# A change to a kernel

A Trainium2 kernel in raw Bass. Each change is traced through the code before it is run; then its result is given, and at the end why.

## The inputs

The reference program's inputs, by name, type and shape:

~~~text
x: float32 [4, 1024, 1024]
fside_BxSxS_0: float32 [4, 1024, 1024]
cond_512: float32 [4, 256]
L0_cond_w: float32 [1024]
L0_cond_u: float32 [1024]
L0_ffn_weight: float32 [1024, 1024]
L0_ffn_bias: float32 [1024]
~~~

## The kernel

This version passes the check below. Parts that the changes do not touch are left out, as marked.

~~~python
from contextlib import ExitStack
import concourse.bass as bass
from concourse import mybir
from concourse.alu_op_type import AluOpType as ALU
P = 128
F32 = mybir.dt.float32
F16 = mybir.dt.float16
BF16 = mybir.dt.bfloat16
ACT = mybir.ActivationFunctionType
AX = mybir.AxisListType
E30 = 10686474581524.463
CAP = 30.0
DEN_MIN = 1e-8
LN_BIAS = 2.0 ** -60
S_MIN = 2.0 ** -40
HI_SCALE = 2.0 ** -2
LO_GAIN = 2.0 ** 7
SIGN = 1.0
TINY = 2.0 ** -126
TINY_GAIN = 2.0 ** 24
SEED = 2
def bi_wkv_binary_ffn(nc, x, k, cond, w, u, weight, bias, out):
    B, T, C = x.shape
    CT = C // P
    TT = T // P
    H = 512
    NH = T // H
    TH = H // P
    N = B * CT
    LAG = CT + 1
    TD = cond.shape[1]
    LAST = N - CT
    NO = 4
    SOON = N - 6
    NX = 3
    NV = 3
    PLAIN = range(TT // 2, TT)
    assert T == C and NH == 2 and CT == 8 and N == 32
    MORE = {9: 0, 10: 2, 11: 5, 12: 7, 13: 9, 17: 19, 18: 21, 19: 23, 20: 26, 21: 28, 22: 30, 23: 32}
    def made(n):
        return 0 if n < LAG else MORE.get(n, 2 * (n - LAG + 1))
    def cleared(n):
        if n < LAG:
            return 0
        return made(n) if made(n) == made(n - 1) else made(n) - 1
    copied = {u - 1: n for n in range(LAST - 1) for u in range(cleared(n - 1), cleared(n))}
    STORED = {11: 23, 12: 24, 13: 24, 14: 25, 15: 25, 16: 26, 17: 26, 18: 27, 19: 28, 20: 28, 21: 29, 22: 29, 23: 30}
# ... lines 48 to 54 left out
    def summed(n):
        return [m for m in range(LAST) if added[m] == n]
    def hurried(n):
        return 2 <= n < LAST and n % 3 == 1
    def split(n):
        return hurried(n) or 2 <= n <= CT
    def ends(n):
        return range(2 * (n // 3 - 1), 2 * (n // 3)) if n % 3 == 0 and 3 <= n <= LAG else range(0)
    def put_off(n):
        return 0 < n < CT and n % 3 == 0
    def tile_of(a, n):
        return a.rearrange("b (q p) (c f) -> b c p q f", p=P, f=P)[n // CT, n % CT]
    with ExitStack() as ctx:
        def sb(name, shape, dt=F32):
            return ctx.enter_context(nc.sbuf_tensor(name, shape, dt))
        def ps(name, shape, dt=F32):
            return ctx.enter_context(nc.psum_tensor(name, shape, dt))
        def sem(name):
            return ctx.enter_context(nc.semaphore(name))
        k_nat = [sb(f"k_nat{p}", [P, TT, P]) for p in range(2)]
        x_nat = [sb(f"x_nat{p}", [P, TT, P]) for p in range(NX)]
        terms = sb("terms", [P, 2 + NV, T])
# ... lines 77 to 90 left out
        junk = o_nat[2][:, :, :].rearrange("p q f -> p (q f)")
        park = [acts[:, 0, 2 * q:2 * q + 2, :].rearrange("p i t -> p (i t)").bitcast(F32) for q in range(TH)]
        parks = acts[:, 0, 0:CT, :].rearrange("p i t -> p (i t)").bitcast(F32).rearrange("p (q c) -> p q c", q=TH)
        ident = sb("ident", [P, P])
        rows = x_end[0:3 * CT, 0, 0:P]
        wub = sb("wub", [P, 3 * CT])
        cond4 = x_end[0:B, 1, 0:TD]
        csum = sb("csum", [B, 1])
        ecs = sb("ecs", [P, B])
        tf1 = sb("tf1", [P, B])
# ... lines 101 to 104 left out
        eew = sb("eew", [P, CT])
        dec = sb("dec", [P, N])
        onem = sb("onem", [P, N])
        scl = sb("scl", [P, N])
# ... lines 109 to 120 left out
        sT = ps("sT", [P, T])
        prod = ps("prod", [P, NH, H])
        yT = ps("yT", [P, TH, P])
        cols = ps("cols", [P, H])
        cols_ps = cols[:, 0:2 * N].rearrange("p (a n) -> p a n", a=2)
        dec_ps, back_ps = cols_ps[:, 0, :], cols_ps[:, 1, :]
        wT = prod[:, :, :].rearrange("p h (c f) -> p (h c) f", f=P)
        x_turned = prod[:, :, :].rearrange("p h f -> p (h f)")
        wub_ps = yT[:, :, :].rearrange("p q f -> p (q f)")[:, 0:3 * CT]
        csum_ps = prod[:, 1, 0:B]
        s_par, s_cond, s_id, s_rows, s_wub, s_csum, s_every, s_ew, s_eew, s_ecs, s_const, s_ucol, s_dve, s_osc, s_gain, s_decays, s_iscl = (
            sem(a) for a in ("s_par", "s_cond", "s_id", "s_rows", "s_wub", "s_csum", "s_every", "s_ew", "s_eew", "s_ecs",
                             "s_const", "s_ucol", "s_dve", "s_osc", "s_gain", "s_decays", "s_iscl"))
        k_in, w_in, num_in = ([sem(f"{a}{p}") for p in range(2)] for a in ("k_in", "w_in", "num_in"))
        x_in = [sem(f"x_in{p}") for p in range(NX)]
        k_first = [sem(f"k_first{i}") for i in range(NH)]
        s_head, s_scl, s_lscl, s_capped = (sem(a) for a in ("s_head", "s_scl", "s_lscl", "s_capped"))
        o_out = [sem(f"o_out{p}") for p in range(NO)]
# ... lines 139 to 142 left out
        s_tail, s_plain = sem("s_tail"), sem("s_plain")
        num_last = [sem(f"num_last{i}") for i in range(NH)]
        s_soon = [sem(f"s_soon{i}") for i in range(N - SOON)]
        st = {a: sem("d_" + a) for a in (
            "kT", "below", "expE", "expU", "sig", "sT", "clamp", "val", "own", "Fd", "Fn", "starts", "yd", "yn", "den",
            "ln", "rec", "chk", "two", "inv", "gate", "base", "hi", "hib", "lo",
            "prod", "ev", "yT", "yc", "abs", "sgn", "wT", "xT", "rawT", "orow", "orow_sb", "early", "early_ev", "early_yT", "early_sb", "soon", "nat", "joined", "scaled",
            "last_half", "last_yn", "prior_up", "prior_down", "res", "prior_hi", "prior_hib", "prior_lo", "last_den", "last_ln", "last_rec", "last_chk", "last_inv", "last_gate",
            "last_base", "last_hi", "last_hib", "last_lo")}
        def seed(eng, *steps):
            for a in steps:
                eng.sem_inc(st[a], SEED)
        def done(eng, a, n):
            eng.wait_ge(st[a], n + 1 + SEED)
        def k_landed(eng, n):
            eng.wait_ge(k_in[n % 2], (n - 1 if n % 2 else n - 2) * 8 + 16)
        def landed(eng, sems, n, p):
            eng.wait_ge(sems[p], (n - p) * 8 + 16)
        def x_landed(eng, n):
            eng.wait_ge(x_in[n % NX], n // NX * 16 + 16)
        def flags(n):
            return dict(wt=int(n < CT), nxt=int(n + 1 < N), nxt3=int(n + 3 < N),
                        mid=int(1 <= n), low=int(2 <= n), late=int(LAG <= n))
        def run(step):
            for n in range(N):
                step(n, n % 2, **flags(n))
        yT_flat = yT[:, :, :].rearrange("p q f -> p (q f)")
        bank = [kT[:, 0:H], kT[:, H:T], prod[:, 0, :], yT_flat, prod[:, 1, :], cols[:, :], sT[:, H:T], sT[:, 0:H]]
        park_bank = 2 * [prod[:, 0, :], prod[:, 1, :], sT[:, 0:H], sT[:, H:T]]
        LATE = [9, 8, 11, 10, 13, 12, 15]
        tails = [bank[TT - 2][:, 0:H // 2], bank[3][:, 0:H // 2]]
        def made_in(u):
            if u == 4 * CT:
                return yT_flat
            return sT[:, u % 2 * H:(u % 2 + 1) * H] if u > 4 * CT and u // 2 % 2 else prod[:, u % 2, :]
        def parked(i):
            return CT - 4 + i // TH
        def time_half(i):
            return slice(H, T) if i == 0 else slice(0, H)
        def x_of(n):
            return x_end[:, n - SOON, :].rearrange("p (q f) -> p q f", q=TT) if n >= SOON else x_nat[n % NX][:, :, :]
        def x_flat(n):
            return x_end[:, n - SOON, :] if n >= SOON else x_nat[n % NX][:, :, :].rearrange("p q f -> p (q f)")
        def o_tail(j):
            if 3 <= j < TT - 2:
                return x_end[:, j - 3, :]
            if j == TT - 1:
                return x_end[:, 3, :]
            a = x_nat[(j + 2) % NX] if j < 3 else k_nat[0]
            return a[:, :, :].rearrange("p q f -> p (q f)")
        def rows_of(j):
            q = (j + TT // 2) % TT
            return slice(q * P, (q + 1) * P)
        def natural(a, j):
            return a[B - 1, rows_of(j), :]
        block = ctx.enter_context(nc.Block())
        @block.sync
        def _(sp):
            for i, a in enumerate((w, u, bias)):
                sp.dma_start(x_end[i * CT:(i + 1) * CT, 0, 0:P], a.rearrange("(c p) -> c p", p=P)).then_inc(s_par, 16)
            sp.dma_start(cond4, cond).then_inc(s_cond, 16)
            sp.wait_ge(s_par, 48)
            sp.wait_ge(s_cond, 16)
            sp.dma_start(k_nat[1][:, :, :], tile_of(k, 1)).then_inc(k_in[1], 16)
            def load_x(n):
                sp.dma_start(x_nat[n % NX][:, :, :], tile_of(x, n)).then_inc(x_in[n % NX], 16)
            def load_tail(j):
                sp.wait_ge(b_in[j], 16)
                sp.dma_start(o_tail(j), natural(out, j)).then_inc(t_in[j], 16)
            def fill(b, q):
                t = slice(q * P, (q + 1) * P)
                sp.dma_start(out[b, t, :], x[b, t, :]).then_inc(x_out[b], 16)
            def fill_last(j):
                sp.dma_start(natural(out, j), natural(x, j)).then_inc(t_out[j], 16)
            load_x(0)
            load_x(1)
            def step(n, p, wt, nxt, nxt3, mid, low, late):
                if wt:
                    done(sp, "wT", n - 2)
                    done(sp, "abs", n - 2)
                    sp.dma_start(w_nat[p][:, :], weight.rearrange("(o p) i -> o p i", p=P)[n])\
                      .then_inc(w_in[p], 16)
                if n == 0:
                    load_x(2)
                if mid and n + 2 < SOON:
                    done(sp, "sT", n - 1)
                    load_x(n + 2)
                if nxt3:
                    done(sp, "kT", n + 1)
                    sp.dma_start(k_nat[1 - p][:, :, :], tile_of(k, n + 3)).then_inc(k_in[1 - p], 16)
                if 1 <= n < 7:
                    sp.dma_start(x_of(SOON + n - 1), tile_of(x, SOON + n - 1)).then_inc(s_soon[n - 1], 16)
                if n == N - 3:
                    done(sp, "gate", SOON + 1)
                    load_tail(4)
                if n == N - 2:
                    done(sp, "gate", SOON + 2)
                    load_tail(5)
                    done(sp, "kT", N - 2)
                    load_tail(6)
                if n == N - 1:
                    done(sp, "gate", SOON + 3)
                    load_tail(7)
                if 1 <= n <= 3 * TT:
                    fill((n - 1) // TT, (n - 1) % TT)
                if 1 <= n <= TT:
                    fill_last(n - 1)
            run(step)
            for j in PLAIN[:-1]:
                done(sp, "res", 2 * j + 1)
                sp.dma_start(natural(out, j), o_tail(j)).then_inc(s_plain, 16)
            for i, (lo, hi) in enumerate(((H, C), (0, H // 2), (H // 2, H))):
                done(sp, "res", 2 * TT - 2 + i)
                sp.dma_start(natural(out, TT - 1)[:, lo:hi], o_tail(TT - 1)[:, lo:hi]).then_inc(s_plain, 16)
            sp.wait_ge(s_plain, 16 * len(PLAIN) + 32)
            for p in range(NO):
                sp.wait_ge(o_out[p], 16 * len(range(p, LAST, NO)))
            sp.wait_ge(s_tail, 16 * (TT - len(PLAIN)))
        @block.gpsimd
        def _(pool):
            seed(pool, "chk", "inv", "base", "lo")
            pool.memset(ident[:, :], 1.0).then_inc(s_id, 1)
            pool.wait_ge(s_id, 1)
            pool.affine_select(out=ident[:, :], in_=ident[:, :], compare_op=ALU.is_equal, fill=0.0, base=0,
                               pattern=[[-1, P]], channel_multiplier=1).then_inc(s_id, 1)
            pool.wait_ge(s_dve, 2)
            pool.tensor_scalar(gain[:, :], tf[:, :], 0.2 / HI_SCALE / (C * SIGN), 0.8 / HI_SCALE / (C * SIGN),
                               ALU.mult, ALU.add).then_inc(s_gain, 1)
# ... lines 271 to 277 left out
            def low_half(n, p):
                done(pool, "hib", n)
                pool.tensor_tensor(acts[:, 1, n % (2 * CT), :], wkv[p][:, :], rec[p][:, :], ALU.subtract)\
                    .then_inc(st["lo"], 1)
            def low_part(n, p, t):
                done(pool, "hib", n)
                return pool.tensor_tensor(acts[:, 1, n % (2 * CT), t], wkv[p][:, t], rec[p][:, t], ALU.subtract)
            def biases(j):
                pool.wait_ge(t_out[j], 16)
                pool.dma_start(natural(out, j), bias.unsqueeze(0).to_broadcast([P, C]), accum_op=ALU.add)\
                    .then_inc(b_in[j], 16)
            def store(m):
                done(pool, "yc", 2 * m + 1)
                pool.wait_ge(x_out[m // CT], 16 * TT)
                pool.dma_start(tile_of(out, m), o_nat[m % NO][:, :, :], accum_op=ALU.add)\
                    .then_inc(o_out[m % NO], 16)
            def last_num(i):
                t = time_half(i)
                pool.dma_start(ekv[(N - 1) % NV][:, t], own[1][:, t], accum_op=ALU.add).then_inc(num_last[i], 16)
            def base(n):
                done(pool, "gate", n)
                landed(pool, num_in, n, n % 2)
                pool.tensor_tensor(wkv[n % 2][:, :], wkv[n % 2][:, :], ekv[n % NV], ALU.mult).then_inc(st["base"], 1)
            def step(n, p, wt, nxt, nxt3, mid, low, late):
                W, R = wkv[1 - p][:, :], rec[1 - p][:, :]
                ready = summed(n)
                if low:
                    base(n - 2)
                if n <= LAST:
                    for m in ready[0:1]:
                        store(m)
                    ready = ready[1:]
                if 3 <= n < TT + 3:
                    biases(n - 3)
                if mid:
                    done(pool, "rec", n - 1)
                    done(pool, "lo", n - 3)
                    pool.tensor_tensor(W, euk[1 - p][:, :], R, ALU.mult).then_inc(st["chk"], 1)
                if split(n):
                    low_part(n - 2, p, slice(0, H))
                elif low:
                    low_half(n - 2, p)
                if mid:
                    done(pool, "two", n - 1)
                    pool.tensor_tensor(W, W, R, ALU.mult).then_inc(st["inv"], 1)
                if n == N - 1:
                    pool.wait_ge(st["last_yn"], 1)
                    last_num(0)
                    done(pool, "gate", n - 1)
                    landed(pool, num_in, n - 1, 1 - p)
                    pool.tensor_tensor(W[:, H:T], W[:, H:T], ekv[(n - 1) % NV][:, H:T], ALU.mult)\
                        .then_inc(st["prior_up"], 1)
                    pool.wait_ge(st["last_yn"], 2)
                    last_num(1)
                    return
                done(pool, "yn", n)
                pool.dma_start(ekv[n % NV], own[p][:, :], accum_op=ALU.add).then_inc(num_in[p], 16)
                if split(n):
                    done(pool, "den", n)
                    low_part(n - 2, p, slice(H, T)).then_inc(st["lo"], 1)
                for m in ready:
                    store(m)
            run(step)
            def join(j):
                pool.wait_ge(t_in[j], 16)
                pool.tensor_tensor(o_tail(j), o_tail(j), park[j - PLAIN[0]], ALU.add).then_inc(st["joined"], 1)
            def add_tail(j):
                done(pool, "res", 2 * j + 1)
                pool.wait_ge(b_in[j], 16)
                pool.dma_start(natural(out, j), o_tail(j), accum_op=ALU.add).then_inc(s_tail, 16)
# ... lines 348 to 358 left out
        def _(pe):
            seed(pe, "kT", "sT", "prod", "yT", "wT")
            def turn(dst, src, what, one):
                for q in range(src):
                    ins = pe.transpose(dst(q), what(q), one)
                return ins
            def k_turn(n, p):
                k_landed(pe, n)
                done(pe, "own", n - 1)
                turn(lambda q: kT[:, q * P:(q + 1) * P], TT, lambda q: k_nat[p][:, q, :],
                     ident[:, :]).then_inc(st["kT"], 1)
            def x_turn(i):
                pe.wait_ge(s_soon[i], 16)
                pe.wait_ge(st["soon"], i)
                turn(lambda q: x_turned[:, q * P:(q + 1) * P], TT, lambda q: x_of(SOON + i)[:, q, :],
                     ident[:, :]).then_inc(st["xT"], 1)
            def s_turn(n):
                done(pe, "sig", n if n < LAST - 1 else SOON - 1)
                done(pe, "gate", n - 1)
                turn(lambda q: sT[:, q * P:(q + 1) * P], TT, lambda q: x_of(n)[:, q, :],
                     ident[:, :]).then_inc(st["sT"], 1)
            def raw_turn(n):
                x_landed(pe, n)
                done(pe, "gate", LAST - 2)
                done(pe, "sig", n - 1)
                turn(lambda q: sT[:, q * P:(q + 1) * P], TT, lambda q: x_of(n)[:, q, :],
                     ident[:, :]).then_inc(st["rawT"], 1)
            def product(u, tiles):
                m, h = u // 2, u % 2
                for c in tiles:
                    for part, view in enumerate((sgn[:, :, :], sgn[:, :, :].bitcast(BF16))):
                        ins = pe.matmul(made_in(u), view[:, c, m % CT * P:m % CT * P + P],
                                        acts[:, part, m // CT % 2 * CT + c, h * H:(h + 1) * H],
                                        start=(part == 0 and c == 0), stop=(part == 1 and c == CT - 1))
                return ins
            def part(u, lo, hi):
                done(pe, "lo", u // (2 * CT) * CT + hi - 1)
                product(u, range(lo, hi))
            def rest(u):
                done(pe, "lo", u // (2 * CT) * CT + CT - 1)
                product(u, range(CT - 1, CT)).then_inc(st["prod"], 1)
            def unit(u):
                done(pe, "lo", u // (2 * CT) * CT + CT - 1)
                done(pe, "ev", u - 2 if u < 4 * CT else u - 4)
                product(u, range(CT)).then_inc(st["prod"], 1)
            def turned(u):
                if 0 <= u < 2 * LAST:
                    done(pe, "ev", u)
                    done(pe, "yc", u - 1)
                    turn(lambda q: yT[:, q, :], TH,
                         lambda q: y_fm[u // 2 % 2][:, u % 2 * H + q * P:u % 2 * H + (q + 1) * P],
                         ident[:, :]).then_inc(st["yT"], 1)
            def begun(i, lo, hi):
                done(pe, "lo", LAST + hi - 1)
                for c in range(lo, hi):
                    for part, view in enumerate((sgn[:, :, :], sgn[:, :, :].bitcast(BF16))):
                        ins = pe.matmul(park_bank[i], view[:, c, i * P:i * P + P],
                                        acts[:, part, LAST // CT % 2 * CT + c, 0:H],
                                        start=(part == 0 and c == 0), stop=(part == 1 and c == parked(i) - 1))
                if hi == parked(i):
                    ins.then_inc(st["early"], 1)
            def early_turn(i):
                pe.wait_ge(st["early_ev"], i + 1)
                done(pe, "yc", 47)
                pe.wait_ge(st["early_sb"], i)
                turn(lambda q: yT[:, q, :], TH,
                     lambda q: y_fm[i // 2 % 2][:, i % 2 * H + q * P:i % 2 * H + (q + 1) * P],
                     ident[:, :]).then_inc(st["early_yT"], 1)
            def across(v, dst, tiles, begin, end):
                for c in tiles:
                    for part, view in enumerate((sgn[:, :, :], sgn[:, :, :].bitcast(BF16))):
                        ins = pe.matmul(dst, acts[:, part, LAST // CT % 2 * CT + c, rows_of(v // 2)],
                                        view[:, c, v % 2 * H:(v % 2 + 1) * H],
                                        start=(begin and part == 0 and c == tiles[0]),
                                        stop=(end and part == 1 and c == tiles[-1]))
                return ins
            pe.wait_ge(s_id, 2)
            pe.wait_ge(s_par, 48)
            pe.transpose(wub_ps, rows, ident[0:3 * CT, 0:3 * CT]).then_inc(s_rows, 1)
            pe.wait_ge(s_csum, 1)
            pe.matmul(csum_ps, csum[:, 0:1].to_broadcast([B, P]), ident[0:B, 0:B], start=True, stop=True)\
              .then_inc(s_every, 1)
            for i in range(NH):
                pe.wait_ge(k_first[i], 16)
                for q in range(i * TH, (i + 1) * TH):
                    ins = pe.transpose(kT[:, q * P:(q + 1) * P], k_nat[0][:, q, :], ident[:, :])
                ins.then_inc(s_head if i == 0 else st["kT"], 1)
            def step(n, p, wt, nxt, nxt3, mid, low, late):
                if n == LAST:
                    raw_turn(LAST)
                    turned(4 * CT - 1)
                    k_turn(n + 1, 1 - p)
                    part(4 * CT + 1, 0, CT - 2)
                    raw_turn(LAST + 1)
                    done(pe, "ev", 4 * CT - 2)
                    part(4 * CT + 4, 0, CT - 2)
                    s_turn(LAST - 1)
                    done(pe, "yc", 4 * CT - 1)
                    part(4 * CT, 0, CT - 2)
                    for u in (4 * CT + 1, 4 * CT + 4, 4 * CT):
                        part(u, CT - 2, CT - 1)
                if n == LAST + 1:
                    done(pe, "gate", LAST - 1)
                    part(4 * CT + 2, 0, CT - 1)
                    k_turn(n + 1, 1 - p)
                    part(4 * CT + 3, 0, CT - 1)
                    rest(4 * CT)
                    rest(4 * CT + 1)
                    rest(4 * CT + 2)
                    turned(4 * CT)
                    rest(4 * CT + 3)
                    rest(4 * CT + 4)
                    turned(4 * CT + 1)
                    unit(4 * CT + 5)
                if n == LAST + 2:
                    turned(34)
                    unit(38)
                    k_turn(n + 1, 1 - p)
                    turned(35)
                    unit(39)
                    turned(36)
                    unit(40)
                    turned(37)
                if n == LAST + 3:
                    unit(41)
                    k_turn(n + 1, 1 - p)
                    turned(38)
                    unit(42)
                    turned(39)
                    unit(43)
                    turned(40)
                    unit(44)
                if n == LAST + 4:
                    turned(41)
                    k_turn(n + 1, 1 - p)
                    unit(45)
                    turned(42)
                    unit(46)
                    turned(43)
                    unit(47)
                    turned(44)
                if n == LAST + 5:
                    begun(0, 0, 3)
                    k_turn(n + 1, 1 - p)
                    turned(45)
                    begun(1, 0, 3)
# ... lines 505 to 559 left out
                if wt:
# ... lines 561 to 564 left out
                    turn(lambda c: wT[:, c, :], CT, lambda c: w_nat[p][:, c * P:(c + 1) * P],
                         ident[:, :]).then_inc(st["wT"], 1)
                if not wt and not late:
                    done(pe, "sgn", CT - 1)
                    pe.wait_ge(s_osc, 1)
                    turn(lambda c: prod[:, c // TH, c % TH * P:(c % TH + 1) * P], CT,
                         lambda c: oscale[:, LAST + c:LAST + c + 1].to_broadcast([P, P]),
                         ident[:, :]).then_inc(st["orow"], 1)
                    pe.wait_ge(st["orow_sb"], 1)
            run(step)
            def opened(v, hi):
                across(v, bank[v], range(hi), True, False)
            def sixth(*results):
                done(pe, "lo", N - 3)
                for v in results:
                    across(v, bank[v], range(CT - 3, CT - 2), False, False)
            pe.wait_ge(st["early_ev"], 5)
            opened(2, CT - 3)
            early_turn(4)
            pe.wait_ge(st["early_ev"], 6)
            opened(4, CT - 3)
            pe.wait_ge(st["early_ev"], 7)
            opened(7, CT - 3)
            early_turn(5)
            pe.wait_ge(st["early_ev"], 8)
            opened(6, CT - 3)
            done(pe, "own", N - 1)
            opened(0, CT - 3)
            early_turn(6)
            opened(1, CT - 3)
            early_turn(7)
            sixth(0, 1, 2, 4, 6, 7)
            pe.wait_ge(st["early_sb"], CT)
            opened(3, CT - 2)
            pe.wait_ge(st["last_yn"], 2)
            opened(5, CT - 2)
            def ended(v, lo):
                across(v, bank[v % TT], range(lo, CT), v >= TT, True).then_inc(st["nat"], 1)
            pe.wait_ge(st["prior_lo"], 1)
            for v in range(TT // 2):
                across(v, bank[v], range(CT - 2, CT - 1), False, False)
            pe.wait_ge(st["last_lo"], 1)
            for v in range(TT // 2):
                ended(v, CT - 1)
            for v in range(TT // 2, TT):
                ended(v, CT - 2)
            pe.wait_ge(st["prior_lo"], 2)
            pe.wait_ge(st["last_lo"], 2)
            for v in LATE:
                done(pe, "res", v - TT)
                ended(v, parked(v % 2 * TH))
            for f, tail in enumerate(tails):
                done(pe, "res", TT + LATE.index(TT + 3))
                for c in range(parked(0), CT):
                    for part, view in enumerate((sgn[:, :, :], sgn[:, :, :].bitcast(BF16))):
                        ins = pe.matmul(tail, acts[:, part, LAST // CT % 2 * CT + c, rows_of(TT - 1)],
                                        view[:, c, f * H // 2:(f + 1) * H // 2],
                                        start=(c == parked(0) and part == 0), stop=(c == CT - 1 and part == 1))
                ins.then_inc(st["nat"], 1)
        @block.scalar
        def _(act):
            seed(act, "below", "expE", "expU", "sig", "ln", "rec", "two", "hi", "hib", "ev", "yc", "abs", "sgn")
            for i in range(NH):
                act.dma_start(k_nat[0][:, i * TH:(i + 1) * TH, :], tile_of(k, 0)[:, i * TH:(i + 1) * TH, :])\
                   .then_inc(k_first[i], 16)
            act.preload_act_table_set("natural_log_exp_and_others")
            act.wait_ge(s_wub, 1)
            act.activation(ew[:, :], wub[:, 0:CT], ACT.Exp).then_inc(s_ew, 1)
            act.wait_ge(s_ew, 1)
            act.activation(eew[:, :], ew[:, :], ACT.Exp, scale=-1.0).then_inc(s_eew, 1)
            act.wait_ge(s_every, 1)
            act.activation(ecs[:, :], csum_ps, ACT.Exp, scale=-1.0).then_inc(s_ecs, 1)
            def below(n, p):
                done(act, "kT", n)
                done(act, "den", n - 2)
                act.activation(ek[p], kT[:, :], ACT.Relu, scale=-1.0, bias=cap[:, 0:1]).then_inc(st["below"], 1)
            def exp_e(n, p):
                act.wait_ge(s_capped, 1)
                done(act, "below", n - 1)
                act.activation(ek[p], ek[p], ACT.Exp, scale=-1.0, bias=capped[:, n:n + 1]).then_inc(st["expE"], 1)
            def exp_u(n, p):
                act.activation(euk[p][:, :], kT[:, :], ACT.Exp, bias=ucol[:, n:n + 1]).then_inc(st["expU"], 1)
            def evac(u):
                m, h = u // 2, u % 2
                act.wait_ge(s_osc, 1)
                done(act, "prod", u)
                if u >= 4:
                    done(act, "yT", u - 4)
                act.activation(y_fm[m % 2][:, h * H:(h + 1) * H], made_in(u), ACT.Identity,
                               scale=oscale[:, m:m + 1], bias=bcol[:, m:m + 1]).then_inc(st["ev"], 1)
            def pair(u):
                m = u // 2
                done(act, "prod", u + 1)
                done(act, "yT", u - 3)
                act.activation(y_fm[m % 2][:, :], sT[:, :] if m % 2 else x_turned, ACT.Identity,
                               scale=oscale[:, m:m + 1], bias=bcol[:, m:m + 1]).then_inc(st["ev"], 2)
            def y_copy(u):
                m, h = u // 2, u % 2
                if h == 0 and m >= NO:
                    act.wait_ge(o_out[m % NO], m // NO * 16)
                done(act, "yT", u)
                act.copy(o_nat[m % NO][:, h * TH:(h + 1) * TH, :], yT[:, :, :]).then_inc(st["yc"], 1)
            def clear(lo, hi):
                for u in range(lo, hi):
                    evac(u)
                    if u >= 1:
                        y_copy(u - 1)
            def inverse(n, p):
                done(act, "den", n)
                done(act, "lo", n - 2)
                act.activation(rec[p][:, :], euk[p][:, :], ACT.Ln, bias=lnb[:, 0:1]).then_inc(st["ln"], 1)
                done(act, "ln", n)
                act.activation(rec[p][:, :], rec[p][:, :], ACT.Exp, scale=-1.0).then_inc(st["rec"], 1)
            def halves(n, p):
                if n >= 2 * CT:
                    done(act, "prod", n // CT * 2 * CT - 2 * CT - 1)
                high = acts[:, 0, n % (2 * CT), :]
                act.mul(high, wkv[p][:, :], 1.0 / LO_GAIN).then_inc(st["hi"], 1)
                done(act, "hi", n)
                act.mul(rec[p][:, :], high, LO_GAIN).then_inc(st["hib"], 1)
            def sums(n, p):
                landed(act, w_in, n, p)
                done(act, "abs", n - 1)
                act.activation(junk, w_nat[p][:, :], ACT.Abs, accum_out=asum[:, n:n + 1])\
                   .then_inc(st["abs"], 1)
            def signs(n):
                done(act, "wT", n)
                act.activation(sgn[:, :, n * P:(n + 1) * P], wT, ACT.Sign, scale=TINY_GAIN, bias=tiny[:, 0:1])\
                   .then_inc(st["sgn"], 1)
            def end_gate(i):
                act.wait_ge(st["xT"], i + 1)
                act.activation(x_end[:, i, :], x_turned, ACT.Sigmoid).then_inc(st["soon"], 1)
            def raw_gate(n):
                act.wait_ge(st["rawT"], n - LAST + 1)
                act.activation(x_flat(n), sT[:, :], ACT.Sigmoid).then_inc(st["sig"], 1)
            def early_evac(i):
                act.wait_ge(st["early"], i + 1)
                if i >= 4:
                    act.wait_ge(st["early_yT"], i - 3)
                else:
                    done(act, "yT", 44 + i)
                act.activation(y_fm[i // 2 % 2][:, i % 2 * H:(i % 2 + 1) * H], park_bank[i], ACT.Identity,
                               scale=oscale[:, LAST + i:LAST + i + 1]).then_inc(st["early_ev"], 1)
            def early_copy(i):
                act.wait_ge(st["early_yT"], i + 1)
                act.copy(parks[:, :, i * P:(i + 1) * P], yT[:, :, :]).then_inc(st["early_sb"], 1)
            act.wait_ge(s_dve, 4)
            act.copy(dec_ps, dec[:, :]).then_inc(s_decays, 1)
            act.wait_ge(s_const, 3)
            act.wait_ge(s_ucol, 2)
            act.wait_ge(s_head, 1)
            act.activation(ek[0][:, 0:H], kT[:, 0:H], ACT.Exp)
            done(act, "kT", 0)
            act.activation(ek[0][:, H:T], kT[:, H:T], ACT.Exp).then_inc(st["expE"], 1)
            act.activation(euk[0][:, :], kT[:, :], ACT.Exp, bias=ucol[:, 0:1]).then_inc(st["expU"], 1)
            act.dma_start(k_nat[0][:, :, :], tile_of(k, 2)).then_inc(k_in[0], 16)
            act.wait_ge(s_scl, 1)
            act.activation(lscl[:, :], scl[:, :], ACT.Ln).then_inc(s_lscl, 1)
            act.wait_ge(s_lscl, 1)
            act.activation(iscl[:, :], lscl[:, :], ACT.Exp, scale=-1.0).then_inc(s_lscl, 1)
            def step(n, p, wt, nxt, nxt3, mid, low, late):
                if mid:
                    inverse(n - 1, 1 - p)
                if n == LAST:
                    y_copy(30)
                if n == LAST + 2:
                    y_copy(34)
                    pair(36)
                if n == LAST + 3:
                    y_copy(37)
                if n == LAST + 4:
                    y_copy(41)
                if n == LAST + 5:
                    y_copy(44)
                    pair(46)
                if n == LAST + 6:
                    early_copy(0)
                    early_evac(2)
                if n == LAST + 7:
                    early_evac(7)
                hasty = hurried(n)
                if hasty:
                    done(act, "base", n - 2)
                    halves(n - 2, p)
                sooner = min(made(n - 1), cleared(n - 1) + 1)
                if late and n < LAST and not hasty:
                    clear(cleared(n - 1), sooner)
                if n == LAST:
                    act.preload_act_table_set("sigmoid_and_others")
                if low and not hasty:
                    done(act, "base", n - 2)
                    halves(n - 2, p)
                if n == LAST + 6:
                    early_copy(1)
                    early_evac(3)
                if n == LAST + 7:
                    early_copy(5)
                if n == LAST:
                    raw_gate(LAST)
                if mid:
                    done(act, "chk", n - 1)
                    act.activation(wkv[1 - p][:, :], wkv[1 - p][:, :], ACT.Copy,
                                   scale=-HI_SCALE * LO_GAIN, bias=2.0 * HI_SCALE * LO_GAIN).then_inc(st["two"], 1)
                if not wt and not late:
                    done(act, "abs", CT - 1)
                    act.wait_ge(s_gain, 1)
                    for b in range(B):
                        ins = act.activation(oscale[:, b * CT:(b + 1) * CT], asum[:, :], ACT.Identity,
                                             scale=gain[:, b:b + 1])
                    ins.then_inc(s_osc, 1)
                if n == LAST:
                    y_copy(4 * CT - 1)
                    raw_gate(LAST + 1)
                    act.preload_act_table_set("natural_log_exp_and_others")
                if late and hasty:
# ... lines 780 to 844 left out
                if not wt and not late:
                    act.wait_ge(st["orow"], 1)
                    act.copy(orow[:, 0:H], prod[:, 0, :])
                    act.copy(orow[:, H:C], prod[:, 1, :]).then_inc(st["orow_sb"], 1)
                if late and n < LAST:
                    clear(later, cleared(n))
# ... lines 851 to 853 left out
            def last_inverse(i):
                t = time_half(i)
                act.wait_ge(st["last_den"], i + 1)
                act.activation(rec[1][:, t], euk[1][:, t], ACT.Ln, bias=lnb[:, 0:1]).then_inc(st["last_ln"], 1)
                act.wait_ge(st["last_ln"], i + 1)
                act.activation(rec[1][:, t], rec[1][:, t], ACT.Exp, scale=-1.0).then_inc(st["last_rec"], 1)
            def last_halves(i):
                t = time_half(i)
                high = acts[:, 0, (N - 1) % (2 * CT), t]
                act.wait_ge(st["last_base"], i + 1)
                act.mul(high, wkv[1][:, t], 1.0 / LO_GAIN).then_inc(st["last_hi"], 1)
                act.wait_ge(st["last_hi"], i + 1)
                act.mul(rec[1][:, t], high, LO_GAIN).then_inc(st["last_hib"], 1)
            def prior_halves(i):
                t = time_half(i)
                high = acts[:, 0, (N - 2) % (2 * CT), t]
                act.wait_ge(st["prior_up" if i == 0 else "prior_down"], 1)
                act.mul(high, wkv[0][:, t], 1.0 / LO_GAIN).then_inc(st["prior_hi"], 1)
                act.wait_ge(st["prior_hi"], i + 1)
                act.mul(rec[0][:, t], high, LO_GAIN).then_inc(st["prior_hib"], 1)
            done(act, "lo", N - 3)
            last_inverse(0)
            last_inverse(1)
            prior_halves(0)
            last_halves(0)
            prior_halves(1)
            last_halves(1)
        @block.vector
        def _(dve):
            seed(dve, "clamp", "val", "own", "Fd", "Fn", "starts", "yd", "yn", "den", "gate", "res")
            c = [0]
            def link(ins):
                c[0] += 1
                ins.then_inc(s_dve, 1)
                dve.wait_ge(s_dve, c[0])
            def per_batch(col):
                return col.unsqueeze(1).to_broadcast([P, B, CT])
            dve.memset(lnb[:, :], LN_BIAS).then_inc(s_const, 1)
            dve.memset(tiny[:, :], TINY).then_inc(s_const, 1)
            dve.memset(cap[:, :], CAP).then_inc(s_const, 1)
            dve.wait_ge(s_cond, 16)
            dve.tensor_reduce(csum[:, :], cond4, AX.X, ALU.add).then_inc(s_csum, 1)
            dve.wait_ge(s_rows, 1)
            dve.tensor_copy(wub[:, :], wub_ps).then_inc(s_wub, 1)
            dve.wait_ge(s_wub, 1)
            dve.tensor_copy(ucol[:, :].rearrange("p (b c) -> p b c", b=B), per_batch(wub[:, CT:2 * CT]))\
               .then_inc(s_ucol, 1)
            dve.tensor_copy(bcol[:, :].rearrange("p (b c) -> p b c", b=B), per_batch(wub[:, 2 * CT:3 * CT]))\
               .then_inc(s_ucol, 1)
            dve.wait_ge(s_ecs, 1)
            link(dve.tensor_scalar(tf1[:, :], ecs[:, :], 1.0, None, ALU.add))
            link(dve.reciprocal(tf[:, :], tf1[:, :]))
            link(dve.tensor_scalar(half[:, :], tf[:, :], 0.5, 0.5, ALU.mult, ALU.add))
            dve.wait_ge(s_eew, 1)
            link(dve.tensor_tensor(dec[:, :].rearrange("p (b c) -> p b c", b=B), per_batch(eew[:, :]),
                                   half[:, :].unsqueeze(2).to_broadcast([P, B, CT]), ALU.mult))
            link(dve.tensor_scalar(onem[:, :], dec[:, :], -1.0, 1.0, ALU.mult, ALU.add))
            link(dve.scalar_tensor_tensor(scl[:, :], dec[:, :], 1.0, onem[:, :], ALU.add, ALU.mult))
            dve.tensor_scalar(scl[:, :], scl[:, :], S_MIN, None, ALU.max).then_inc(s_scl, 1)
            dve.wait_ge(s_scl, 1)
            link(dve.reciprocal(back[:, :], scl[:, :]))
            def shares():
                link(dve.tensor_tensor(back_ps, back[:, :], dec[:, :], ALU.mult))
            def forward(buf, n, kind):
                d = dec_ps[:, n:n + 1].to_broadcast([P, T])
                dve.tensor_tensor_scan(buf, d, buf, 0.0, ALU.mult, ALU.add).then_inc(st["F" + kind], 1)
            def starts(n, p):
                done(dve, "Fd", n)
                done(dve, "Fn", n)
                dve.tensor_tensor(y_start[:, :].unsqueeze(2), terms[:, p:3 + n % NV:2 + n % NV - p, T - 1:T],
                                  back_ps[:, n:n + 1].unsqueeze(1).to_broadcast([P, 2, 1]), ALU.mult)\
                   .then_inc(st["starts"], 1)
            def backward(buf, n, kind):
                d = dec_ps[:, n:n + 1].to_broadcast([P, T])
                i = 0 if kind == "d" else 1
                done(dve, "starts", n)
                dve.tensor_tensor_scan(buf[:, ::-1], d, buf[:, ::-1], y_start[:, i:i + 1], ALU.mult, ALU.add)\
                   .then_inc(st["y" + kind], 1)
            def gate(n):
                done(dve, "inv", n)
                if n < LAST:
                    done(dve, "sT", n)
                elif n < SOON:
                    done(dve, "sig", n)
                else:
                    dve.wait_ge(st["soon"], n - SOON + 1)
                W = wkv[n % 2][:, :]
                dve.scalar_tensor_tensor(W, W, HI_SCALE * LO_GAIN / DEN_MIN, sT[:, :] if n < LAST else x_flat(n),
                                         ALU.min, ALU.mult).then_inc(st["gate"], 1)
            def step(n, p, wt, nxt, nxt3, mid, low, late):
                E, V, U = ek[p], ekv[n % NV], euk[p][:, :]
                done(dve, "expE", n)
                if n == 0:
                    dve.tensor_scalar(E, E, E30, scl[:, 0:1], ALU.min, ALU.mult).then_inc(st["clamp"], 1)
                    shares()
                    done(dve, "clamp", 0)
                done(dve, "base", n - NV)
                done(dve, "expU", n)
                dve.tensor_tensor(V, E, kT[:, :], ALU.mult).then_inc(st["val"], 1)
                if low:
                    landed(dve, num_in, n - 2, p)
                dve.scalar_tensor_tensor(own[p][:, :], U, E30, kT[:, :], ALU.min, ALU.mult)\
                   .then_inc(st["own"], 1)
                if n == 0:
                    dve.wait_ge(s_decays, 1)
                forward(E, n, "d")
                done(dve, "val", n)
                forward(V, n, "n")
                starts(n, p)
                if n == N - 1:
                    return
                backward(V, n, "n")
                backward(E, n, "d")
                done(dve, "yd", n)
                dve.scalar_tensor_tensor(U, U, E30, E, ALU.min, ALU.add).then_inc(st["den"], 1)
                if mid:
                    gate(n - 1)
            run(step)
            S = HI_SCALE * LO_GAIN
            def last_den(i):
                t = time_half(i)
                dve.scalar_tensor_tensor(euk[1][:, t], euk[1][:, t], E30, ek[1][:, t], ALU.min, ALU.add)\
                   .then_inc(st["last_den"], 1)
            def last_yn(i):
                t = time_half(i)
                V, d = ekv[(N - 1) % NV], dec_ps[:, N - 1:N].to_broadcast([P, H])
                if i == 0:
                    done(dve, "starts", N - 1)
                dve.tensor_tensor_scan(V[:, t][:, ::-1], d, V[:, t][:, ::-1], y_start[:, 1 - i:2 - i],
                                       ALU.mult, ALU.add).then_inc(st["last_yn" if i else "last_half"], 1)
                if i == 0:
                    done(dve, "yd", N - 1)
                    dve.wait_ge(st["last_half"], 1)
                    dve.tensor_copy(y_start[:, 0:1], V[:, H:H + 1]).then_inc(st["last_yn"], 1)
                    dve.wait_ge(st["last_yn"], 1)
            def last_chk(i):
                t = time_half(i)
                dve.wait_ge(st["last_rec"], i + 1)
                dve.scalar_tensor_tensor(wkv[1][:, t], euk[1][:, t], -S, rec[1][:, t], ALU.mult, ALU.mult)\
                   .then_inc(st["last_chk"], 1)
            def last_inv(i):
                t = time_half(i)
                dve.wait_ge(st["last_chk"], i + 1)
                dve.scalar_tensor_tensor(wkv[1][:, t], wkv[1][:, t], 2.0 * S, rec[1][:, t], ALU.add, ALU.mult)\
                   .then_inc(st["last_inv"], 1)
            def last_gate(i):
                t = time_half(i)
                W = wkv[1][:, t]
                dve.wait_ge(st["last_inv"], i + 1)
                dve.wait_ge(st["soon"], N - SOON)
                dve.scalar_tensor_tensor(W, W, S / DEN_MIN, x_end[:, N - 1 - SOON, t], ALU.min, ALU.mult)\
                   .then_inc(st["last_gate"], 1)
            def last_base(i):
                t = time_half(i)
                W = wkv[1][:, t]
                dve.wait_ge(st["last_gate"], i + 1)
                dve.wait_ge(num_last[i], 16)
                dve.tensor_tensor(W, W, ekv[(N - 1) % NV][:, t], ALU.mult).then_inc(st["last_base"], 1)
            def prior_down():
                W = wkv[0][:, 0:H]
                done(dve, "gate", N - 2)
                landed(dve, num_in, N - 2, 0)
                dve.tensor_tensor(W, W, ekv[(N - 2) % NV][:, 0:H], ALU.mult).then_inc(st["prior_down"], 1)
            def prior_lo(i):
                t = time_half(i)
                dve.wait_ge(st["prior_hib"], i + 1)
                dve.tensor_tensor(acts[:, 1, (N - 2) % (2 * CT), t], wkv[0][:, t], rec[0][:, t], ALU.subtract)\
                   .then_inc(st["prior_lo"], 1)
            def last_lo(i):
                t = time_half(i)
                dve.wait_ge(st["last_hib"], i + 1)
                dve.tensor_tensor(acts[:, 1, (N - 1) % (2 * CT), t], wkv[1][:, t], rec[1][:, t], ALU.subtract)\
                   .then_inc(st["last_lo"], 1)
# ... lines 1027 to 1051 left out
            def plain(i, v, a, o):
                dve.wait_ge(st["nat"], TT + i + 1)
                dve.tensor_tensor(a, a, orow[:, o], ALU.mult).then_inc(st["scaled"], 1)
                dve.wait_ge(st["scaled"], i + 1)
                dve.wait_ge(st["joined"], v // 2 - PLAIN[0] + 1)
                dve.tensor_tensor(o_tail(v // 2)[:, o], a, o_tail(v // 2)[:, o], ALU.add).then_inc(st["res"], 1)
# ... lines 1058 to 1061 left out
_INS = ["x", "fside_BxSxS_0", "cond_512", "L0_cond_w", "L0_cond_u", "L0_ffn_weight", "L0_ffn_bias"]
_OUTS = [((4, 1024, 1024), "float32")]
def kernel(**inputs):
# ... lines 1065 to 1070 left out
    for name in _INS:
        a = _np.ascontiguousarray(inputs[name])
        arrays[f"in_{name}_dram"] = a
        args.append(nc.dram_tensor(f"in_{name}_dram", a.shape, _mybir.dt.from_np(a.dtype), kind="ExternalInput").ap())
    for i, (shape, dtype) in enumerate(_OUTS):
        dt = _mybir.dt.from_np(_np.dtype(dtype))
        args.append(nc.dram_tensor(f"out_{i}_dram", shape, dt, kind="ExternalOutput").ap())
# ... lines 1078 to 1081 left out
~~~

## The check

Each version is built for the chip and then run in the instruction-level simulator with its race detector on. The run must end, and the outputs must be finite and agree with the reference within bounds. A version can fail by a data race, a semaphore race, a deadlock, NaN or inf, wrong values, a read of memory that it has not written, or a refusal by the build. The simulator fills memory that was never written with NaN and refuses most reads of bytes that still belong to an earlier tile.

## Change 1, to the kernel above

~~~diff
--- before.py
+++ after.py
@@ -198,6 +198,7 @@
         block = ctx.enter_context(nc.Block())
         @block.sync
         def _(sp):
+            sp.dma_start(k_nat[0][:, 0:TH, :], tile_of(k, 0)[:, 0:TH, :]).then_inc(k_first[0], 16)
             for i, a in enumerate((w, u, bias)):
                 sp.dma_start(x_end[i * CT:(i + 1) * CT, 0, 0:P], a.rearrange("(c p) -> c p", p=P)).then_inc(s_par, 16)
             sp.dma_start(cond4, cond).then_inc(s_cond, 16)
@@ -624,9 +625,7 @@
         @block.scalar
         def _(act):
             seed(act, "below", "expE", "expU", "sig", "ln", "rec", "two", "hi", "hib", "ev", "yc", "abs", "sgn")
-            for i in range(NH):
-                act.dma_start(k_nat[0][:, i * TH:(i + 1) * TH, :], tile_of(k, 0)[:, i * TH:(i + 1) * TH, :])\
-                   .then_inc(k_first[i], 16)
+            act.dma_start(k_nat[0][:, TH:TT, :], tile_of(k, 0)[:, TH:TT, :]).then_inc(k_first[1], 16)
             act.preload_act_table_set("natural_log_exp_and_others")
             act.wait_ge(s_wub, 1)
             act.activation(ew[:, :], wub[:, 0:CT], ACT.Exp).then_inc(s_ew, 1)
@@ -708,8 +707,6 @@
             def early_copy(i):
                 act.wait_ge(st["early_yT"], i + 1)
                 act.copy(parks[:, :, i * P:(i + 1) * P], yT[:, :, :]).then_inc(st["early_sb"], 1)
-            act.wait_ge(s_dve, 4)
-            act.copy(dec_ps, dec[:, :]).then_inc(s_decays, 1)
             act.wait_ge(s_const, 3)
             act.wait_ge(s_ucol, 2)
             act.wait_ge(s_head, 1)
@@ -718,6 +715,8 @@
             act.activation(ek[0][:, H:T], kT[:, H:T], ACT.Exp).then_inc(st["expE"], 1)
             act.activation(euk[0][:, :], kT[:, :], ACT.Exp, bias=ucol[:, 0:1]).then_inc(st["expU"], 1)
             act.dma_start(k_nat[0][:, :, :], tile_of(k, 2)).then_inc(k_in[0], 16)
+            act.wait_ge(s_dve, 4)
+            act.copy(dec_ps, dec[:, :]).then_inc(s_decays, 1)
             act.wait_ge(s_scl, 1)
             act.activation(lscl[:, :], scl[:, :], ACT.Ln).then_inc(s_lscl, 1)
             act.wait_ge(s_lscl, 1)
~~~

### Trace

1. The hunks, in order.
 - Hunk 1 (sync): the load of `k_nat[0][:, 0:TH, :]` (q 0..3) becomes SP's first DMA and increments `k_first[0]` by 16.
 - Hunk 2 (scalar): ACT's loop shrinks to one DMA, `k_nat[0][:, TH:TT, :]` (q 4..7), on `k_first[1]`.
 - Hunk 3 (scalar): `act.wait_ge(s_dve, 4)` and `act.copy(dec_ps, dec[:, :]).then_inc(s_decays, 1)` leave the head of the prologue.
 - Hunk 4 (scalar): both lines return after `exp` of tile 0 and the `k_in[0]` DMA. Touched: the `cols` bank, `dec`, `s_dve`, `s_decays`.

2. Hunks 1 and 2, shapes. TH = 4 and TT = 8, so the slices equal the old i = 0 and i = 1 slices: [128, 4, 128] fp32 on both sides, no cast. PE reads under `pe.wait_ge(k_first[i], 16)`: i = 0 transposes q 0..3, i = 1 q 4..7. Each semaphore has one DMA and reaches 16 once. SP's waits on `s_par` 48 and `s_cond` 16 count other semaphores.

3. Is `k_nat[0]` overwritten early? The reload `act.dma_start(k_nat[0][:, :, :], tile_of(k, 2))` follows `done(act, "kT", 0)`, a wait for kT ≥ 3: seed 2 plus the i = 1 transposes. It also follows `act.wait_ge(s_head, 1)` for i = 0. Both halves have landed and been read by then.

4. What did ACT's early `s_dve` ≥ 4 wait cover? The instructions now ahead of it read `kT` (under `s_head` and kT), and `ucol` (under `s_ucol` 2), and write `ek[0]` and `euk[0]`. None reads `tf`, `half` or `dec`. The copy keeps its wait: link 4 is the `dec` write (tf1 = 1, tf = 2, half = 3, dec = 4).

5. Deadlock? DVE reaches `s_dve` 4 needing `s_ecs` and `s_eew`, both raised earlier in ACT's stream. DVE's `dve.wait_ge(s_decays, 1)` sits in step 0 after `own`. ACT reaches the copy needing only kT 3 and `s_dve` 4. No cycle forms.

6. Readers of `dec_ps`. `forward(E, 0, "d")` follows `dve.wait_ge(s_decays, 1)`, and every later scan is behind it in DVE's stream. The data dependency holds.

7. The other half of the bank. `cols = ps("cols", [P, H])` is 512 fp32, 2 KiB per partition, one bank. `cols_ps = cols[:, 0:2 * N]` with N = 32 gives `dec_ps` columns 0..31 and `back_ps` columns 32..63, all 128 partitions. DVE writes `back_ps` in `shares()`: `link(dve.tensor_tensor(back_ps, back[:, :], dec[:, :], ALU.mult))`, called in step 0 after `done(dve, "expE", n)` and the clamp. Question: what orders ACT's copy into columns 0..31 against this DVE write?

8. In the passing version the copy stood ahead of the `ek[0]` activations in ACT's queue. The expE increment to 3 came from a later ACT instruction, and the Trainium skill, page "PSUM — Partial Sum Buffer", gives ScalarE's queue as strict FIFO. So `done(dve, "expE", 0)` put the copy ahead of `shares()`.

9. After the change ACT's order is: `ek[0][:, H:T]` (expE → 3), `euk[0]` (expU → 3), DMA issue, `s_dve` ≥ 4, copy. DVE's order is: expE ≥ 3, clamp, `shares()` (link 8: onem 5, scl 6, back 7, shares 8), then `done(dve, "expU", n)`, V, own, `s_decays`.
 - Copy before `shares()`: DVE's waits up to `shares()` are expE, `s_scl` and its own links. `s_decays` comes three instructions later. Not ordered.
 - `shares()` before copy: ACT waits for `s_dve` ≥ 4 only, and `shares()` raises it to 8. Not ordered.
 Both engines start from the same expE increment, and each runs one 1024-element instruction (`euk` on ACT, the clamp on DVE) before its write to `cols`, so the two writes fall close in time.

10. Do disjoint columns excuse it? The same page of the Trainium skill states that two different engines on one bank and quadrant collide even at disjoint columns, ScalarE against VectorE included, and that colliding writes are mostly dropped. Both writes cover all four quadrants. This is an unguarded PSUM bank conflict. No omitted lines lie between these prologue instructions on either engine.

11. Remaining places. Both accesses read `dec` in SBUF, read against read. `starts(0, 0)` reads `back_ps` after link 8 and after `s_decays`. `s_decays` has one increment and one wait. `lscl` still follows `act.wait_ge(s_scl, 1)`. No allocation changes.

12. Weighing. The DMA move, the semaphores and the data dependencies close in steps 2 to 6. The missing order between `act.copy(dec_ps, ...)` and `shares()` on the `cols` bank holds on every schedule and is met in step 0, ahead of any output. The forecast is a data race, as a PSUM bank conflict.

Verdict before the run: it fails with a data race (chance of passing: 12 in 100).

### Result

The version failed with a data race.

~~~text
PsumBankConflict: PSUM bank conflict (core 0): DVE WRITE(cols) and the earlier Activation WRITE(cols) both use PSUM bank 7, partitions 0-31, and nothing orders them: the earlier instruction is Activation instruction #9 and engine DVE is only synchronized with Activation instructions through #6.
Prior Instruction I-3103 : ACT TensorCopy wait:S[s_dve]>=4 out=[dt.float32@cols_set:[[512, 128], [1, 32]]] in=[dt.float32@dec_set:[[32, 128], [1, 32]]]  update:S[s_decays]++1
Current Instruction I-4176 : DVE TensorTensor out=[dt.float32@cols_set+32:[[512, 128], [1, 32]]] in=[dt.float32@back_set:[[32, 128], [1, 32]], dt.float32@dec_set:[[32, 128], [1, 32]]] op=AluOpType.mult  update:S[s_dve]++1
~~~

## Trying a fix

Step 9 found this: Activation #9 is `act.copy(dec_ps, ...)`, DVE is synchronized only through #6, and both write bank 7 (`cols`). Hunk 4 set it off. DVE must take `s_decays` before `shares()`; ACT's late copy can then stay.

~~~diff
--- before.py
+++ after.py
@@ -945,4 +945,5 @@
                 if n == 0:
                     dve.tensor_scalar(E, E, E30, scl[:, 0:1], ALU.min, ALU.mult).then_inc(st["clamp"], 1)
+                    dve.wait_ge(s_decays, 1)
                     shares()
                     done(dve, "clamp", 0)
@@ -954,6 +955,4 @@
                 dve.scalar_tensor_tensor(own[p][:, :], U, E30, kT[:, :], ALU.min, ALU.mult)\
                    .then_inc(st["own"], 1)
-                if n == 0:
-                    dve.wait_ge(s_decays, 1)
                 forward(E, n, "d")
                 done(dve, "val", n)
~~~

The moved wait puts ACT's copy before link 8, and step 0's `forward` still follows it in DVE's stream. The copy needs only `s_dve` 4 and tile 0's activations, all available before `shares()`, so no cycle forms. `s_decays` keeps one increment and one wait. `lscl` needs `s_scl`, which precedes the new wait. What remains is a second fault that the bank conflict hid, for example in left-out lines; that seems unlikely. Chance of passing: 92 in 100.

The patched version passed the check.

The pass bears out the missing order between the two writes; the patched version was not run on a chip. The patch cures it, though tile 0's `V` and `own` writes now also wait for the copy. Calling `shares()` just after the old wait would order the two writes without making `V` and `own` wait for the copy (not run). "DVE must take `s_decays` before `shares()`" is too strong: an ACT wait for `s_dve` 8 before the copy gives the opposite order (not run).

## Why change 1 failed

The rule comes from the Trainium skill, page "PSUM — Partial Sum Buffer": two engines on one bank and quadrant must be ordered, even at disjoint columns. In the passing kernel `done(dve, "expE", n)` gave that order, because the copy stood ahead of the expE activation in ACT's queue.

On a chip the two writes collide if they overlap in time; that page gives status 1004 and mostly dropped writes, which would leave stale `dec_ps` or `back_ps` values (not run).

The trace in hindsight. Steps 7 to 10 decided it. Two statements are false, neither affecting the finding. Step 5, "needing only kT 3 and `s_dve` 4": ACT also waits on `s_wub`, `s_ew`, `s_every`, `s_const` 3, `s_ucol` 2 and `s_head`. Step 9, "waits up to `shares()` are expE, `s_scl` and its own links": DVE also waits on `s_cond`, `s_rows`, `s_wub`, `s_ecs` and `s_eew`, none of them raised by the copy or by anything after it. Step 9's "three instructions later" holds when the `V` write, the `own` write and the `s_decays` wait itself are counted and the other waits between are not. No deciding step rested on left-out lines, though the count in step 11 of one increment and one wait for `s_decays`, which the try's forecast repeats for the patched version, can be checked only in the printed ones. The trace named no second fault, and the pass of the patched version showed none.

To carry over. When an instruction that reads or writes PSUM moves behind a semaphore increment of its engine, list every other engine's access, read or write, to the same bank and quadrant, disjoint columns included, and check whether that increment was the only thing ordering them.
